# A change to a kernel

A Trainium2 kernel in raw Bass. Each change is traced through the code before it is run; then its result is given, and at the end why.

## The inputs

From the reference program:

~~~python
kernel_name = 'mk_hybrid_d1_jaxref_r4_33d7ad'
~~~

The reference program's inputs, by name, type and shape:

~~~text
L0_attn_a_x: float32 [8, 1024, 256]
L0_attn_a_wq: float32 [256, 256]
L0_attn_a_bq: float32 [256]
L0_attn_a_wk: float32 [256, 256]
L0_attn_a_bk: float32 [256]
L0_attn_a_wv: float32 [256, 256]
L0_attn_a_bv: float32 [256]
L0_attn_a_wo: float32 [256, 256]
L0_attn_a_bo: float32 [256]
L0_attn_a_w3d: float32 [3, 256]
L0_attn_a_b3d: float32 [3]
L0_attn_b_Wkqv: float32 [16, 256, 48]
L0_attn_b_bkqv: float32 [16, 48]
L0_ffn_W_r: float32 [256, 256]
L0_ffn_W_k: float32 [256, 256]
L0_ffn_W_v: float32 [256, 256]
L0_ffn_mu_r: float32 [256]
L0_ffn_mu_k: float32 [256]
~~~

## The kernel

This version passes the check below. Parts that the changes do not touch are left out, as marked.

~~~python
from contextlib import ExitStack
import concourse.bass as bass
from concourse import mybir
F32 = mybir.dt.float32
BF16 = mybir.dt.bfloat16
ALU = mybir.AluOpType
ACT = mybir.ActivationFunctionType
AX = mybir.AxisListType
P = 128
B, S, C = 8, 1024, 256
H, HD = 16, 16
NT = S // P
NC = C // P
HALF = S // 2
TPH = HALF // P
GH = 4
# ... lines 17 to 27 left out
K_SLOTS = (HI, MID, LO, HI, MID, HI)
Q_SLOTS = (HI, HI, HI, MID, MID, LO)
KROWS = HD * len(K_SLOTS)
SROWS = KROWS + 2
MAX_BANKS, EXP_BANKS = 3, 2
STACKS = 3
# ... lines 34 to 37 left out
KEY_PIECES = [(kt, P * kt, HALF) for kt in range(TPH)] + \
             [(kt, max(HALF, P * kt), S) for kt in range(NT)]
DIAGONAL = [q0 == P * kt for kt, q0, _ in KEY_PIECES]
NTH_DIAGONAL = [sum(DIAGONAL[:m]) for m in range(len(KEY_PIECES))]
# ... lines 42 to 44 left out
NP = len(KEY_PIECES)
# ... lines 46 to 50 left out
P1_AT = [sum(S - P * j for j in range(kt)) for kt in range(NT)]
P1_COLS = sum(S - P * j for j in range(NT))
def bass_hybrid(nc, x, wq, bq, wk, bk, wv, bv, wo, bo, w3d, b3d, wkqv, bkqv, w_r, w_k, w_v,
                mu_r, mu_k, out):
    parts_dram = nc.dram_tensor("parts_dram", [B, 2, NHT, 3, HD, H8, S], BF16, kind="Internal").ap()
    nc.disable_value_cache = True
    with ExitStack() as ctx:
# ... lines 58 to 66 left out
        o_bank = psum("o_bank")
# ... lines 68 to 81 left out
        xb = sb("xb", [P, NT, C])
# ... lines 83 to 105 left out
        ks = [sb(f"ks{r}", [SROWS, GH, S], BF16) for r in range(STACKS)]
        qs = [sb(f"qs{r}", [SROWS, GH, S], BF16) for r in range(STACKS)]
# ... lines 108 to 113 left out
        on = sb("on", [P, TPH, GH, HD])
# ... lines 115 to 125 left out
        raw_loaded, rows_loaded, cleared, consts_ready, rows_ready, bv_spread, weights_ready = (
            sem(n) for n in ("raw_loaded", "rows_loaded", "cleared", "consts_ready", "rows_ready",
# ... lines 128 to 132 left out
        STAGES = ("att1", "ffn2", "proj3", "ffn4")
# ... lines 134 to 143 left out
        FF = ("ffn2", "ffn4")
        diff_done, xr_ready, xk_ready, k_full, r_full, kr_ready, ka_ready, rexp_done, rlog_done, th_ready, v_full, tm_ready, x_added = (
            {s: sem(f"{s}_{n}") for s in FF} for n in (
# ... lines 147 to 150 left out
                             "v3_full", "v3_ready"))
        part_stored = [sem(f"part_stored{k}") for k in range(2)]
        stack_ready = [sem(f"stack_ready{r}") for r in range(STACKS)]
        max_full, max_free, c_step, negmax_ready, negmaxT_full, negmaxT_ready, crow_ready = (
            sem(n) for n in ("max_full", "max_free", "c_step", "negmax_ready", "negmaxT_full",
                             "negmaxT_ready", "crow_ready"))
        s_full, exp_done, sel_done, pv_done, ot_ready, on_full, rsum_done, on_ready, xb_added = (
            sem(n) for n in ("s_full", "exp_done", "sel_done", "pv_done", "ot_ready",
                             "on_full", "rsum_done", "on_ready", "xb_added"))
        o_full = [sem(f"o_full{h}") for h in range(2)]
        third_ready = sem("third_ready")
        rows_of_ones = sem("rows_of_ones")
        stats_seen, p1_seen, exp_seen, scores_seen = (
# ... lines 164 to 169 stand in the diff
            dve = nc.vector
            def statistics(h):
                base = 6 * n + 3 * h
                ready(h)
                for t in range(TPH):
                    last = dve.bn_stats(st[:, t, :], src[:, TPH * h + t, :])
                last.then_inc(ln_step[s], 1)
                dve.wait_ge(ln_step[s], base + 1).then_inc(stats_seen, 1)
                for t in range(TPH):
                    last = dve.bn_aggr(mv[:, t, :], st[:, t, :])
                last.then_inc(ln_step[s], 1)
                dve.wait_ge(ln_step[s], base + 2)
                dve.tensor_scalar(var_eps[:, :], mv[:, :, 1], EPS, None, ALU.add).then_inc(ln_step[s], 1)
            def apply(h):
                dve.wait_ge(rstd_ready[s], 2 * n + h + 1)
                if h == 1:
                    dve.wait_ge(tr_full[s], 4 * n + 2)
                for t in range(TPH):
                    last = dve.tensor_scalar(dst[:, t, :], src[:, TPH * h + t, :], mv[:, t, 0:1],
                                             rstd[:, t:t + 1], ALU.subtract, ALU.mult)
                last.then_inc(xh_ready[s], 1)
            return statistics, apply
# ... lines 192 to 197 stand in the diff
            statistics(1)
            yield
            yield
            apply(1)
            yield
        def dve_att1(n):
            dve = nc.vector
            def loaded(h):
                dve.wait_ge(x_loaded[h], 16 * n + 16)
            def values(t):
                dve.wait_ge(v1_full, 8 * n + t + 1)
                dve.tensor_tensor(vp[:, t, 0:C + 3], side[t % 2][:, 0:C + 3], bias_vp[:, :],
                                  ALU.add).then_inc(vp_ready, 1)
# ... lines 211 to 215 left out
            def distance(p):
                kt, q0, q1 = KEY_PIECES[p]
                w = q1 - q0
                dve.wait_ge(sum_ready, NP * n + p + 1)
                dve.wait_ge(third_ready, NP * n + p + 1)
                dve.scalar_tensor_tensor(out=sq[:, p % 2, 0, 0:w], in0=sq[:, p % 2, 0, 0:w],
                                         scalar=TINY, in1=sq[:, p % 2, 2, 0:w],
                                         op0=ALU.max, op1=ALU.add).then_inc(dist2_ready, 1)
            def residual(t):
                dve.wait_ge(pv1_full, 8 * n + t + 1)
                dve.reciprocal(rinv1[:, t:t + 1], side[t % 2][:, ONE:ONE + 1]).then_inc(rinv_done, 1)
                dve.wait_ge(rinv_done, 8 * n + t + 1)
                dve.scalar_tensor_tensor(out=xa[:, t, :], in0=side[t % 2][:, 0:C],
                                         scalar=rinv1[:, t:t + 1], in1=xa[:, t, :],
                                         op0=ALU.mult, op1=ALU.add).then_inc(x1_done, 1)
# ... lines 231 to 236 stand in the diff
            values(0)
            values(1)
            yield
            values(2)
            values(3)
            negate(0)
            dve.wait_ge(xh_ready["att1"], 2 * n + 1)
            statistics(1)
            yield
            apply(1)
            yield
            yield
            values(4)
            values(5)
            yield
            values(6)
            values(7)
            negate(1)
            yield
            yield
            yield
            for p in range(NP + 2):
# ... lines 259 to 265 stand in the diff
        def dve_ffn(s, src, n, half=None, batch3=None):
            dve = nc.vector
            def ready(h):
                if s == "ffn2":
                    dve.wait_ge(x1_done, 8 * n + TPH * (h + 1))
                else:
                    dve.wait_ge(xb_added, 8 * n + 2 * (NG - 1) + h + 1)
            def mix(h):
                before = xtb[:, :, HALF * h:HALF * h + HALF]
                for dst, mu, done in ((xk, MUK, xk_ready), (xr, MUR, xr_ready)):
                    if h == 1:
                        dve.wait_ge((k_full if dst is xk else r_full)[s], 4 * n + 2)
                    for c in range(NC):
                        if dst is xk:
                            dve.wait_ge(diff_done[s], 4 * n + 2 * h + c + 1)
                        last = dve.scalar_tensor_tensor(
                            out=dst[:, c, :], in0=diff[:, c, :], scalar=cols[:, mu + c:mu + c + 1],
                            in1=before[:, c, :], op0=ALU.mult, op1=ALU.add)
                    last.then_inc(done[s], 1)
            def gate(h, j):
                if j == 0:
                    dve.wait_ge(xr_ready[s], 2 * n + (h + 1 if half is not None else 2))
                    if h == 1:
                        dve.wait_ge(x_added[s], 2 * n + 1)
                dve.wait_ge(th_ready[s], 4 * n + 2 * h + j + 1)
                dve.wait_ge(v_full[s], 4 * n + 2 * h + j + 1)
                dve.tensor_tensor(tm[:, 2 * j:2 * j + 2, :], th[:, 2 * j:2 * j + 2, :],
                                  side[j][:, :].rearrange("p (t c) -> p t c", c=C),
# ... lines 294 to 308 stand in the diff
                gate(half, 0)
                yield
                gate(half, 1)
                yield
                yield
                return
            yield from dve_normalise(s, src, xhb, n, ready)
            mix(0)
            yield
            for _ in range(4):
                yield
            mix(1)
            gate(0, 0)
# ... lines 322 to 324 left out
            for _ in range(4):
# ... lines 326 to 354 left out
        def dve_values3(n, jobs=range(4)):
            if n is None:
                return
            for j in jobs:
                nc.vector.wait_ge(v3_full, 4 * n + j + 1)
                for t in range(2):
                    last = nc.vector.tensor_tensor(
                        v3[:, 2 * j + t, :, 0:HD],
                        side[j % 2][:, C * t:C * (t + 1)].rearrange("p (h d) -> p h d", d=HD),
                        bv3[:, :, :], ALU.add)
                last.then_inc(v3_ready, 1)
# ... lines 366 to 370 left out
        def act_att1(n):
# ... lines 372 to 377 left out
            def square(p, c):
                if p >= NP:
                    return
                kt, q0, q1 = KEY_PIECES[p]
# ... lines 382 to 392 left out
            def transform(p, k):
                if not 0 <= p < NP:
                    return
                kt, q0, q1 = KEY_PIECES[p]
                w = q1 - q0
                d = sq[:, p % 2, 0, 0:w]
                at = P1_AT[kt] + q0 - P * kt
                if k == 0:
                    act.wait_ge(dist2_ready, NP * n + p + 1)
                    act.activation(d, d, ACT.Ln).then_inc(log_done, 1)
                elif k == 1:
                    act.wait_ge(log_done, NP * n + p + 1)
                    act.activation(d, d, ACT.Exp, scale=0.5).then_inc(dist_done, 1)
                else:
                    if p == 0:
                        act.wait_ge(pv1_full, 8 * n)
                    act.wait_ge(dist_done, NP * n + p + 1)
# ... lines 410 to 415 stand in the diff
            yield
            yield
            positions(0, 0)
            positions(1, 0)
            yield
            act_transposed("att1", xta, 0, n, 1)
            yield
            yield
            yield
            positions(2, 0)
            positions(0, 1)
            yield
            positions(1, 1)
            positions(2, 1)
            yield
            for p in range(NP + 2):
                square(p, 0)
                transform(p - 1, 0)
                square(p, 1)
# ... lines 435 to 444 stand in the diff
                if h == 1:
                    act.wait_ge(ka_ready[s], 4 * n + j + 1)
                act.activation(kr[:, j, :], side[j][:, :], ACT.Relu).then_inc(kr_ready[s], 1)
            def sigmoid(h, j, k):
                job = 4 * n + 2 * h + j + 1
                r = th[:, 2 * j:2 * j + 2, :]
                if k == 0:
                    if h == 1:
                        act.wait_ge(tm_ready[s], 4 * n + j + 1)
                    act.wait_ge(r_full[s], job)
                    act.activation(r, side[j][:, :].rearrange("p (t c) -> p t c", c=C),
                                   ACT.Exp, scale=-1.0).then_inc(rexp_done[s], 1)
                elif k == 1:
                    act.wait_ge(rexp_done[s], job)
                    act.activation(r, r, ACT.Ln, bias=1.0).then_inc(rlog_done[s], 1)
# ... lines 460 to 465 stand in the diff
            yield
            yield
            if half is None:
                act_transposed(s, xtb, 1, n, 1)
                yield
            for h in (range(2) if half is None else (half,)):
                for j in range(2):
                    relu_k(h, j)
                    yield
                sigmoid(h, 0, 0)
                yield
                sigmoid(h, 1, 0)
                sigmoid(h, 0, 1)
                yield
                sigmoid(h, 0, 2)
                sigmoid(h, 1, 1)
                yield
                sigmoid(h, 1, 2)
                yield
            if half is not None:
# ... lines 486 to 491 stand in the diff
            yield
            yield
            act_transposed("proj3", xta, 0, n, 1)
            yield
            for j in range(8):
                kq, ht = (j // NHT) % 2, j % NHT
                act.wait_ge(kq_full, 8 * n + j + 1)
                if j >= 2:
                    act.wait_ge(lo_done, 8 * n + j - 1)
                else:
                    act.wait_ge(lo_done, 8 * n)
                act.activation(x32[:, j % 2, :], side[j % 2][:, :], ACT.Identity,
                               bias=cols[:, BKQ + 2 * kq + ht:BKQ + 2 * kq + ht + 1]).then_inc(x32_ready, 1)
                yield
            yield
            yield
        def pool_rstd(s, n, h):
            nc.gpsimd.wait_ge(ln_step[s], 6 * n + 3 * h + 3)
            nc.gpsimd.tensor_tensor(rstd[:, :], var_eps[:, :], minus_half[:, :],
                                    ALU.pow).then_inc(rstd_ready[s], 1)
        def pool_att1(n):
            pool = nc.gpsimd
            def select(p):
                kt, q0, _ = KEY_PIECES[p]
                if not DIAGONAL[p]:
                    return
                block = p1[:, P1_AT[kt]:P1_AT[kt] + P]
                pool.wait_ge(p1_exp, NP * n + p + 1).then_inc(p1_seen, 1)
# ... lines 520 to 526 stand in the diff
                yield
            for p in range(NP + 2):
                if p >= 2:
                    select(p - 2)
                yield
                if p < NP:
                    w = KEY_PIECES[p][2] - KEY_PIECES[p][1]
# ... lines 534 to 542 stand in the diff
                    pool.wait_ge(xr_ready[s], 2 * n + 1)
                    if half is not None:
                        pool.wait_ge(x_added[s], 2 * n + 1)
                for c in range(NC):
                    pool.wait_ge(xt_ready[s], 4 * n + 2 * h + c + 1)
                    pool.tensor_tensor(diff[:, c, :], xtb[:, c, 1 + HALF * h:1 + HALF * (h + 1)],
                                       xtb[:, c, HALF * h:HALF * (h + 1)],
                                       ALU.subtract).then_inc(diff_done[s], 1)
            def square_k(h, j):
                pool.wait_ge(kr_ready[s], 4 * n + 2 * h + j + 1)
                pool.tensor_tensor(ka[:, j, :], kr[:, j, :], kr[:, j, :],
                                   ALU.mult).then_inc(ka_ready[s], 1)
            def add(h):
                pool.wait_ge(tm_ready[s], 4 * n + 2 * h + 2)
                x_half = src[:, TPH * h:TPH * (h + 1), :]
                pool.tensor_tensor(x_half, x_half, tm[:, :, :], ALU.add).then_inc(x_added[s], 1)
            def add_pair(h, j):
                pool.wait_ge(tm_ready[s], 4 * n + 2 * h + j + 1)
                pair = src[:, TPH * h + 2 * j:TPH * h + 2 * j + 2, :]
                last = pool.tensor_tensor(pair, pair, tm[:, 2 * j:2 * j + 2, :], ALU.add)
# ... lines 563 to 571 stand in the diff
                yield
                square_k(half, 0)
                yield
                square_k(half, 1)
                yield
# ... lines 577 to 587 stand in the diff
            difference(0)
            yield
            yield
            yield
            square_k(0, 0)
            yield
            square_k(0, 1)
            yield
            difference(1)
            yield
            yield
            yield
            add(0)
            yield
            square_k(1, 0)
            yield
            square_k(1, 1)
            yield
            yield
            yield
            add_pair(1, 0)
            add_pair(1, 1)
# ... lines 610 to 615 stand in the diff
            yield
            yield
            yield
            yield
            for j in range(8):
                nc.gpsimd.wait_ge(mid_done, 8 * n + j + 1)
                nc.gpsimd.tensor_tensor(parts[:, j % 2, LO, :], x32[:, j % 2, :], parts[:, j % 2, MID, :],
                                        ALU.subtract).then_inc(lo_done, 1)
                yield
            yield
        def sp_att1(n):
            if isinstance(n, int) and n < 2:
                for h in range(2):
                    sp_load(n, h)
# ... lines 630 to 636 stand in the diff
                nc.sync.wait_ge(lo_done, 8 * n + j + 1)
                nc.sync.dma_start(
                    parts_dram[n, kq, ht].rearrange("r d h n -> (d h) r n")[:, :, HALF * h:HALF * (h + 1)],
                    parts[:, j % 2, :, :]).then_inc(part_stored[j % 2], 16)
                yield
            for g in ((0, 1, 2) if isinstance(n, int) and n == 0 else (1, 2)):
                sp_stack(n, g)
            yield
        def sp_load(n, h):
            if not (isinstance(n, int) and n == 0):
                nc.sync.wait_ge(xb_copied[h], 16 * n)
                nc.sync.wait_ge(xh_ready["proj3"], 2 * n)
            nc.sync.dma_start(xa[:, TPH * h:TPH * (h + 1), :],
                              x_tok[n][:, TPH * h:TPH * (h + 1), :]).then_inc(x_loaded[h], 16)
        def sp_copy(n, h):
# ... lines 652 to 654 left out
            nc.sync.dma_start(xb[:, TPH * h:TPH * (h + 1), :], xa[:, TPH * h:TPH * (h + 1), :]
                              ).then_inc(xb_copied[h], 16)
        def sp_store(n, h):
            nc.sync.wait_ge(x_added["ffn4"], 2 * n + h + 1)
            nc.sync.dma_start(out_tok[n][:, TPH * h:TPH * (h + 1), :], xb[:, TPH * h:TPH * (h + 1), :]
                              ).then_inc(out_stored[h], 16)
        def sp_stack(n, g):
# ... lines 662 to 669 left out
            src = parts_dram[n]
            def copy(to, kq, slot, part, count):
                nc.sync.dma_start(
                    to[HD * slot:HD * (slot + count), :, :],
                    src[kq, ht, part:part + count].rearrange("r d h n -> (r d) h n")[:, h0:h0 + GH, :]
                ).then_inc(stack_ready[r], 16)
            copy(ks[r], 0, 0, HI, 3)
            copy(ks[r], 0, 3, HI, 2)
            copy(ks[r], 0, 5, HI, 1)
# ... lines 679 to 681 left out
        def side_job(k, taken, value):
            if emptied[k] is not None:
# ... lines 684 to 686 left out
        def pe_transposed(s, src, n, h):
            nc.tensor.wait_ge(xh_ready[s], 2 * n + h + 1)
            for c in range(NC):
                bank = side_job(c, xt_ready[s], 4 * n + 2 * h + c + 1)
                for t in range(TPH):
                    mm = nc.tensor.transpose(bank[:, P * t:P * (t + 1)], src[:, t, P * c:P * (c + 1)],
                                             ident[:, :])
                mm.then_inc(tr_full[s], 1)
        def pe_att1(n):
# ... lines 696 to 708 left out
                    mm = pe.transpose(bank[:, P * t:P * (t + 1)],
                                      vp[:, TPH * h + t, POS + c:POS + c + 1].to_broadcast([P, P]),
                                      ident[:, :])
                mm.then_inc(pb_full, 1)
            def attend(t):
                m = t + 1 if t < TPH else TPH + t + 1
                pe.wait_ge(p1_exp, NP * n + m)
                pe.wait_ge(p1_sel, NT * n + t + 1)
                bank = side_job(t % 2, x1_done, 8 * n + t + 1)
                for kt in range(t + 1):
                    at = P1_AT[kt] + P * (t - kt)
                    mm = pe.matmul(bank[:, 0:VC], p1[:, at:at + P], vp[:, kt, :],
                                   start=(kt == 0), stop=(kt == t))
# ... lines 722 to 727 stand in the diff
                if pair:
                    for t in pair:
                        values(t)
                else:
                    positions(0, 0)
                    positions(1, 0)
                    yield
                    pe_transposed("att1", xha, n, 1)
                yield
            positions(2, 0)
            positions(0, 1)
            yield
            positions(1, 1)
            positions(2, 1)
            yield
            for p in range(NP + 2):
# ... lines 744 to 750 stand in the diff
            def keys(h, j):
                pe.wait_ge(xk_ready[s], 2 * n + h + 1)
                bank = side_job(j, kr_ready[s], 4 * n + 2 * h + j + 1)
                for c in range(NC):
                    mm = pe.matmul(bank[:, :], wkT[:, c, P * j:P * (j + 1)], xk[:, c, :],
                                   start=(c == 0), stop=(c == NC - 1))
                mm.then_inc(k_full[s], 1)
            def pair(h, j, lhs, rhs, full, taken):
                bank = side_job(j, taken, 4 * n + 2 * h + j + 1)
                for t in range(2):
                    at = P * (2 * j + t)
                    for c in range(NC):
                        mm = pe.matmul(bank[:, C * t:C * (t + 1)], lhs[:, c, at:at + P], rhs[:, c, :],
                                       start=(c == 0), stop=(c == NC - 1))
                mm.then_inc(full, 1)
            def receptance(h, j):
                pe.wait_ge(xr_ready[s], 2 * n + h + 1)
                pair(h, j, xr, wrT, r_full[s], rexp_done[s])
# ... lines 769 to 781 stand in the diff
                yield
            for h in (range(2) if half is None else (half,)):
                for product in (keys, receptance, values):
                    for j in range(2):
                        product(h, j)
                        yield
            if half is not None:
# ... lines 789 to 794 stand in the diff
            yield
            yield
            pe_transposed("proj3", xha, n, 1)
            yield
            for j in range(8):
                h, kq, ht = j // 4, (j // NHT) % 2, j % NHT
                pe.wait_ge(xt_ready["proj3"], 4 * n + 2 * h + 2)
                bank = side_job(j % 2, x32_ready, 8 * n + j + 1)
                for c in range(NC):
                    mm = pe.matmul(bank[:, :], wkq[:, c, kq, ht, :, :], xta[:, c, HALF * h:HALF * (h + 1)],
                                   start=(c == 0), stop=(c == NC - 1))
                mm.then_inc(kq_full, 1)
                yield
            yield
            yield
        def pe_values3(n, jobs=range(4)):
            if n is None:
                return
            for j in jobs:
                bank = side_job(j % 2, v3_ready, 4 * n + j + 1)
                for t in range(2):
                    at = P * (2 * j + t)
                    for c in range(NC):
                        mm = nc.tensor.matmul(bank[:, C * t:C * (t + 1)], xta[:, c, at:at + P],
                                              wv3[:, c, :, :], start=(c == 0), stop=(c == NC - 1))
                mm.then_inc(v3_full, 1)
# ... lines 821 to 826 left out
        def pe_att3(i, t, s):
# ... lines 828 to 836 left out
            for j in heads:
                if t < NG * NP:
# ... lines 839 to 843 left out
                    pe.matmul(max_bank[k % MAX_BANKS][:, 0:k1 - k0], qs[r][0:KROWS, j, P * tile:P * (tile + 1)],
                              ks[r][0:KROWS, j, k0:k1], start=True, stop=True).then_inc(max_full, 1)
                if 0 <= e < NG * NP:
                    g, m = divmod(e, NP)
                    kt, q0, q1 = KEY_PIECES[m]
# ... lines 849 to 851 left out
                    pe.matmul(exp_bank[k % EXP_BANKS][:, 0:q1 - q0], ks[r][:, j, P * kt:P * (kt + 1)],
                              qs[r][:, j, q0:q1], start=True, stop=True).then_inc(s_full, 1)
            if s == 1 and 1 <= e <= NG * NP:
                g, m = divmod(e - 1, NP)
                kt, q0, q1 = KEY_PIECES[m]
# ... lines 857 to 862 left out
                for j in range(GH):
                    mm = pe.matmul(o_bank[32 * j:32 * j + VW, q0 - HALF * h:q1 - HALF * h],
# ... lines 865 to 867 left out
        def pe_rows3(i, t, s):
            pe = nc.tensor
            g = negmax_group(t, s)
            if g is not None:
# ... lines 872 to 877 left out
            for h in range(2):
                g = output_group(t, s, h)
                if g is not None:
# ... lines 881 to 885 left out
        def act_att3(i, t, s):
            act = nc.scalar
            e = t - LEAD
            if 0 <= e < NG * NP:
                m = e % NP
                kt, q0, q1 = KEY_PIECES[m]
# ... lines 892 to 900 left out
            for h, at in ((0, TPH + 1), (1, NP + 1)):
                if e >= at and (e - at) % NP == 0 and (e - at) // NP < NG:
# ... lines 903 to 905 left out
                    act.activation(ot[:, h, :], o_bank[:, :], ACT.Copy).then_inc(ot_ready, 1)
        def dve_att3(i, t, s):
            dve = nc.vector
            if t < NG * NP:
# ... lines 910 to 914 left out
                for j in range(2 * s, 2 * s + 2):
                    k = GH * t + j
                    dve.wait_ge(max_full, GH * NG * NP * i + k + 1).then_inc(scores_seen, 1)
                    if k1 == P * (tile + 1):
                        dve.tensor_tensor_reduce(max_bank[k % MAX_BANKS][:, 0:w], max_bank[k % MAX_BANKS][:, 0:w],
                                                 mask[:, HALF - w:HALF], 1.0, LOWEST, ALU.add, ALU.max,
# ... lines 921 to 936 left out
        def dve_rows3(i, t, s):
            dve = nc.vector
            g = negmax_group(t, s)
            if g is not None:
# ... lines 941 to 946 left out
            for h in range(2):
                g = output_group(t, s, h)
                if g is not None:
# ... lines 950 to 959 left out
        def pool_att3(i, t, s):
# ... lines 961 to 967 left out
        def pool_rows3(i, t, s):
            pool = nc.gpsimd
            for h in range(2):
                g = output_group(t, s, h)
                if g is not None:
                    pool.wait_ge(on_ready, 8 * i + 2 * g + h + 1)
                    pool.wait_ge(xb_copied[h], 16 * i + 16)
                    x_half = xb[:, TPH * h:TPH * (h + 1), GH * HD * g:GH * HD * (g + 1)]
                    pool.tensor_tensor(x_half, x_half, on[:, :, :, :].rearrange("p t j d -> p t (j d)"),
                                       ALU.add).then_inc(xb_added, 1)
        def sp_rows3(i, t, s):
            g = negmax_group(t, s)
            if g is not None:
                r = STACK_OF[g]
                nc.sync.wait_ge(negmaxT_ready, NG * i + g + 1)
                for c in range(2):
                    nc.sync.dma_start(qs[r][KROWS + c:KROWS + c + 1, :, :], neg_maxT[:, c, :]
# ... lines 985 to 987 left out
        def chain(*stages):
            for stage in stages:
                yield from stage
        def run(chunks):
            for _ in chunks:
                pass
        def has_rows(u):
            t, s = divmod(u, 2)
            return negmax_group(t, s) is not None or any(output_group(t, s, h) is not None for h in range(2))
        def places(front, back):
            free = [u for u in range(2 * SLOTS) if not has_rows(u)]
            dense = [u for u in free if u < DENSE][:front]
            rest, sparse = [u for u in free if u < BACK][len(dense):], front - len(dense)
            return dense + [rest[len(rest) * k // sparse] for k in range(sparse)] + \
                [u for u in free if u >= BACK][:back]
        def attend_with(att, rows, i, chunks, front, back, is_pe):
            at = places(front, back)
            assert len(at) == len(set(at)) == front + back and max(at) < 2 * SLOTS - 1
            for u in range(2 * SLOTS):
                t, s = divmod(u, 2)
                att(i, t, s)
                if not is_pe and u - 1 in at:
                    next(chunks)
# ... lines 1011 to 1017 stand in the diff
            def attend(i, chunks, front):
                attend_with(att, rows, i, chunks, front, N_HALF_FFN, enter is not None)
            run(before(0))
            run(first(0))
            attend(0, chain(before(1), ffn4(0, 0)), N_BEFORE)
            run(first(1))
            with eng.Fori(0, B - 2) as r:
# ... lines 1025 to 1035 stand in the diff
            yield
        def idle(n):
# ... lines 1038 to 1044 stand in the diff
        def _(sp):
            for k, w in enumerate((wv, wo, w_r, w_k, w_v)):
                sp.dma_start(raw[:, k, :, :], w.rearrange("(a p) c -> p a c", p=P)).then_inc(raw_loaded, 16)
            sp.dma_start(raw3d, w3d).then_inc(raw_loaded, 16)
            for a in range(NC):
                sp.dma_start(raw_kqv[:, a, :, :],
                             wkqv[:, P * a:P * (a + 1), :].rearrange("h c f -> c h f")).then_inc(raw_loaded, 16)
            for row, v in ((bv_row, bv), (mur_row, mu_r), (muk_row, mu_k)):
                sp.dma_start(row, v.rearrange("(a n) -> a n", a=1)).then_inc(rows_loaded, 16)
            sp.dma_start(rows[:, 3 * C:3 * C + H * 48],
                         bkqv.rearrange("(a h) f -> a (h f)", a=1)).then_inc(rows_loaded, 16)
            sp.dma_start(bo_all, bo.rearrange("(a n) -> a n", a=1).to_broadcast([P, C])).then_inc(rows_loaded, 16)
            sp.dma_start(bias_vp[:, C:C + 3],
# ... lines 1058 to 1060 left out
            def before(n):
                return chain(sp_att1(n), no_ffn(n), sp_proj3(n))
# ... lines 1063 to 1069 left out
            def last(n):
                for h in range(2):
                    sp_store(n, h)
                    if not (isinstance(n, int) and n == B - 1):
                        sp_copy(n + 1, h)
                    if not isinstance(n, int):
                        sp_load(n + 2, h)
                for _ in range(N_LAST):
                    yield
            schedule(sp, lambda i, t, s: None, sp_rows3, before, first, no_ffn, last)
            for h in range(2):
                sp.wait_ge(out_stored[h], 16 * B)
        @block.gpsimd
        def _(pool):
            pool.memset(ident[:, :], 0.0).then_inc(cleared, 1)
            pool.memset(identb[:, :], 0.0).then_inc(cleared, 1)
            pool.memset(mask[:, :], 0.0).then_inc(cleared, 1)
            pool.wait_ge(cleared, 3)
            for m in (ident, identb):
                pool.affine_select(out=m[:, :], in_=m[:, :], compare_op=ALU.not_equal, fill=1.0, base=0,
                                   pattern=[[-1, P]], channel_multiplier=1).then_inc(consts_ready, 1)
            tail = mask[:, HALF - P:HALF]
            pool.affine_select(out=tail, in_=tail, compare_op=ALU.is_ge, fill=LOWEST, base=0,
                               pattern=[[-1, P]], channel_multiplier=1).then_inc(consts_ready, 1)
            pool.memset(minus_half[:, :], -0.5).then_inc(consts_ready, 1)
# ... lines 1095 to 1105 stand in the diff
                return chain(act_att1(n), act_ffn("ffn2", n), act_proj3(n))
# ... lines 1107 to 1118 stand in the diff
                dve.tensor_copy(bkq_row[:, q, :, :, :],
                                kqv_row[:, :, :, HD * q:HD * (q + 1)].rearrange("p t h d -> p t d h")
                                ).then_inc(rows_ready, 1)
            kqv = raw_kqv.rearrange("p a (t h) f -> p a t h f", t=NHT)
            for a in range(NC):
                for q in range(2):
                    for t in range(NHT):
                        dve.tensor_copy(wkq[:, a, q, t, :, :],
                                        kqv[:, a, t, :, HD * q:HD * (q + 1)].rearrange("p h d -> p d h"))
            dve.tensor_copy(wv3[:, :, :, :], raw_kqv[:, :, :, 2 * HD:3 * HD])
            job = 0
            for dst in (wvp, wrT, wkT, wvT):
                for a in range(NC):
# ... lines 1132 to 1149 left out
            dve.tensor_tensor(bias_vp[:, 0:C], side[job % 2][:, 0:C], bo_all, ALU.add).then_inc(setup_taken, 1)
# ... lines 1151 to 1157 left out
            dve.wait_ge(consts_ready, 7)
            def first(n):
                if isinstance(n, int) and n == 0:
                    dve_values3(0)
                yield
            def before(n):
                return chain(dve_att1(n), dve_ffn("ffn2", xa, n), dve_proj3(n))
            schedule(dve, dve_att3, dve_rows3, before, first,
                     lambda n, h, batch3=None: dve_ffn("ffn4", xb, n, h, batch3), idle)
        @block.tensor
        def _(pe):
            pe.wait_ge(consts_ready, 2)
# ... lines 1170 to 1189 left out
            for a in range(NC):
                mm = pe.transpose(bank[:, 3 * a:3 * (a + 1)], raw3d[:, P * a:P * (a + 1)], ident[0:3, 0:3])
            mm.then_inc(setup_full, 1)
            pe.wait_ge(bv_spread, 3)
            bank = setup_job()
            for a in range(NC):
                mm = pe.matmul(bank[:, 0:C], bv_wide[:, a, :], wvp[:, a, 0:C], start=(a == 0), stop=(a == NC - 1))
            mm.then_inc(setup_full, 1)
            for c in range(NC):
                bank = setup_job()
                for a in range(NC):
                    mm = pe.matmul(bank[:, 0:C], raw[:, 0, a, P * c:P * (c + 1)], wvp[:, a, 0:C],
                                   start=(a == 0), stop=(a == NC - 1))
# ... lines 1203 to 1209 stand in the diff
                yield
            def enter(n):
                emptied[0] = (tm_ready["ffn4"], 4 * n - 3)
                emptied[1] = (on_ready, 8 * n)
            def before(n):
                return chain(pe_att1(n), pe_ffn("ffn2", n), pe_proj3(n))
            schedule(pe, pe_att3, pe_rows3, before, first, lambda n, h, batch3=None: pe_ffn("ffn4", n, h, batch3), idle, enter)
_INS = ['L0_attn_a_x', 'L0_attn_a_wq', 'L0_attn_a_bq', 'L0_attn_a_wk', 'L0_attn_a_bk', 'L0_attn_a_wv',
        'L0_attn_a_bv', 'L0_attn_a_wo', 'L0_attn_a_bo', 'L0_attn_a_w3d', 'L0_attn_a_b3d',
        'L0_attn_b_Wkqv', 'L0_attn_b_bkqv', 'L0_ffn_W_r', 'L0_ffn_W_k', 'L0_ffn_W_v', 'L0_ffn_mu_r',
        'L0_ffn_mu_k']
_OUTS = [((B, S, C), 'float32')]
def kernel(**inputs):
# ... lines 1223 to 1238 left out
~~~

## The check

Each version is built for the chip and then run in the instruction-level simulator with its race detector on. The run must end, and the outputs must be finite and agree with the reference within bounds. A version can fail by a data race, a semaphore race, a deadlock, NaN or inf, wrong values, a read of memory that it has not written, or a refusal by the build. The simulator fills memory that was never written with NaN and refuses most reads of bytes that still belong to an earlier tile.

## Change 1, to the kernel above

~~~diff
--- before.py
+++ after.py
@@ -164,6 +164,8 @@
             sem(name) for name in ("stats_seen", "p1_seen", "exp_seen", "scores_seen"))
         x_tok = x.rearrange("b (t p) c -> b p t c", p=P)
         out_tok = out.rearrange("b (t p) c -> b p t c", p=P)
+        def is_wide(p):
+            return p < NP and KEY_PIECES[p][2] - KEY_PIECES[p][1] > 2 * P
         def summed_after(p):
             return [t for t in range(NT) if (t if t < TPH else TPH + t) == p - 2]
         def normaliser(s, src, dst, n, ready):
@@ -192,6 +194,7 @@
         def dve_normalise(s, src, dst, n, ready):
             statistics, apply = normaliser(s, src, dst, n, ready)
             statistics(0)
+            yield
             yield
             apply(0)
             nc.vector.wait_ge(xh_ready[s], 2 * n + 1)
@@ -231,6 +234,7 @@
             statistics, apply = normaliser("att1", xa, xha, n, loaded)
             statistics(0)
             yield
+            yield
             apply(0)
             yield
             yield
@@ -259,7 +263,8 @@
                 yield
                 for t in summed_after(p):
                     residual(t)
-                yield
+                if is_wide(p):
+                    yield
                 if p < NP:
                     distance(p)
                 yield
@@ -294,15 +299,17 @@
                                   ALU.mult).then_inc(tm_ready[s], 1)
             if half is not None:
                 statistics, apply = normaliser(s, src, xhb, n, ready)
+                if batch3 is not None:
+                    dve_values3(batch3, [0, 1])
+                    yield
+                    dve_values3(batch3, [2, 3])
                 statistics(half)
-                dve_values3(batch3, [0])
+                yield
                 yield
                 apply(half)
-                dve_values3(batch3, [1])
                 yield
                 yield
                 mix(half)
-                dve_values3(batch3, [2, 3])
                 yield
                 for _ in range(4):
                     yield
@@ -410,6 +417,7 @@
                     act.activation(p1[:, at:at + w], d, ACT.Exp, scale=-SCALE).then_inc(p1_exp, 1)
             yield
             yield
+            yield
             act.wait_ge(v3_full, 4 * n)
             act_transposed("att1", xta, 0, n, 0)
             yield
@@ -435,10 +443,11 @@
                 yield
                 transform(p - 1, 1)
                 square(p, 2)
-                yield
+                if is_wide(p):
+                    yield
                 transform(p - 1, 2)
                 yield
-        def act_ffn(s, n, half=None):
+        def act_ffn(s, n, half=None, batch3=None):
             act = nc.scalar
             def relu_k(h, j):
                 act.wait_ge(k_full[s], 4 * n + 2 * h + j + 1)
@@ -460,6 +469,9 @@
                 else:
                     act.wait_ge(rlog_done[s], job)
                     act.activation(r, r, ACT.Exp, scale=-1.0).then_inc(th_ready[s], 1)
+            if batch3 is not None:
+                yield
+            yield
             yield
             yield
             act_transposed(s, xtb, 1, n, half or 0)
@@ -486,6 +498,7 @@
                 yield
         def act_proj3(n):
             act = nc.scalar
+            yield
             yield
             yield
             act_transposed("proj3", xta, 0, n, 0)
@@ -520,7 +533,7 @@
                 pool.affine_select(out=block, in_=block, compare_op=ALU.is_ge, fill=0.0, base=0,
                                    pattern=[[1, P]], channel_multiplier=-1).then_inc(p1_sel, 1)
             pool_rstd("att1", n, 0)
-            for _ in range(4):
+            for _ in range(5):
                 yield
             pool_rstd("att1", n, 1)
             for _ in range(7):
@@ -534,9 +547,10 @@
                     pool.wait_ge(sq_ready, NP * n + p + 1)
                     pool.tensor_tensor(sq[:, p % 2, 0, 0:w], sq[:, p % 2, 0, 0:w],
                                        sq[:, p % 2, 1, 0:w], ALU.add).then_inc(sum_ready, 1)
-                yield
-                yield
-        def pool_ffn(s, src, n, half=None):
+                if is_wide(p):
+                    yield
+                yield
+        def pool_ffn(s, src, n, half=None, batch3=None):
             pool = nc.gpsimd
             def difference(h):
                 if h == 1:
@@ -563,9 +577,12 @@
                 if j == 1:
                     last.then_inc(x_added[s], 1)
             if half is not None:
+                if batch3 is not None:
+                    yield
                 pool_rstd(s, n, half)
                 yield
                 yield
+                yield
                 difference(half)
                 yield
                 yield
@@ -577,11 +594,13 @@
                 yield
                 yield
                 yield
-                add(half)
+                add_pair(half, 0)
+                add_pair(half, 1)
                 yield
                 return
             pool_rstd(s, n, 0)
             yield
+            yield
             pool_rstd(s, n, 1)
             yield
             yield
@@ -610,6 +629,7 @@
             yield
         def pool_proj3(n):
             pool_rstd("proj3", n, 0)
+            yield
             yield
             pool_rstd("proj3", n, 1)
             yield
@@ -630,7 +650,7 @@
             for _ in range(N_ATT1):
                 yield
         def sp_proj3(n):
-            for _ in range(6):
+            for _ in range(7):
                 yield
             for j in range(8):
                 h, kq, ht = j // 4, (j // NHT) % 2, j % NHT
@@ -722,6 +742,7 @@
                 mm.then_inc(pv1_full, 1)
             yield
             yield
+            yield
             pe_transposed("att1", xha, n, 0)
             yield
             for pair in ((0, 1), (2, 3), None, (4, 5), (6, 7)):
@@ -744,7 +765,8 @@
                 yield
                 for t in summed_after(p):
                     attend(t)
-                yield
+                if is_wide(p):
+                    yield
                 yield
         def pe_ffn(s, n, half=None, batch3=None):
             pe = nc.tensor
@@ -769,13 +791,14 @@
             def values(h, j):
                 pe.wait_ge(ka_ready[s], 4 * n + 2 * h + 2)
                 pair(h, j, ka, wvT, v_full[s], tm_ready[s])
-            pe_values3(batch3, [0])
-            yield
-            pe_values3(batch3, [1])
-            yield
+            if batch3 is not None:
+                pe_values3(batch3, [0, 1])
+                yield
+                pe_values3(batch3, [2, 3])
+            for _ in range(3):
+                yield
             pe_transposed(s, xhb, n, half or 0)
             yield
-            pe_values3(batch3, [2, 3])
             yield
             if half is None:
                 pe_transposed(s, xhb, n, 1)
@@ -789,6 +812,7 @@
                 yield
         def pe_proj3(n):
             pe = nc.tensor
+            yield
             yield
             yield
             pe_transposed("proj3", xha, n, 0)
@@ -1011,7 +1035,8 @@
                 rows(i, t, s)
                 if is_pe and u in at:
                     next(chunks)
-        N_ATT1, N_FFN, N_HALF_FFN, N_PROJ3 = 11 + 3 * (NP + 2), 17, 11, 15
+        N_ATT1 = 12 + sum(3 if is_wide(p) else 2 for p in range(NP + 2))
+        N_FFN, N_HALF_FFN, N_PROJ3 = 18, 12, 16
         N_BEFORE = N_ATT1 + N_FFN + N_PROJ3
         N_LAST = 2
         def schedule(eng, att, rows, before, first, ffn4, last, enter=None):
@@ -1025,11 +1050,11 @@
                 if enter:
                     enter(r + 1)
                 attend(r + 1, chain(ffn4(r, 1, r + 1), last(r), before(r + 2), ffn4(r + 1, 0)),
-                       N_HALF_FFN + N_LAST + N_BEFORE)
+                       1 + N_HALF_FFN + N_LAST + N_BEFORE)
                 run(first(r + 2))
             if enter:
                 enter(B - 1)
-            attend(B - 1, chain(ffn4(B - 2, 1, B - 1), last(B - 2), ffn4(B - 1, 0)), N_HALF_FFN + N_LAST)
+            attend(B - 1, chain(ffn4(B - 2, 1, B - 1), last(B - 2), ffn4(B - 1, 0)), 1 + N_HALF_FFN + N_LAST)
             run(ffn4(B - 1, 1))
             run(last(B - 1))
         def nothing(n):
@@ -1038,7 +1063,7 @@
             for _ in range(N_LAST):
                 yield
         def no_ffn(n, half=None, batch3=None):
-            for _ in range(N_FFN if half is None else N_HALF_FFN):
+            for _ in range(N_FFN if half is None else N_HALF_FFN + (batch3 is not None)):
                 yield
         block = ctx.enter_context(nc.Block())
         @block.sync
@@ -1095,11 +1120,14 @@
             pool.memset(xtb[:, :, 0:1], 0.0).then_inc(consts_ready, 1)
             pool.memset(vp[:, :, ONE:ONE + 1], 1.0).then_inc(consts_ready, 1)
             pool.memset(v3[:, :, :, HD:VW], 1.0).then_inc(consts_ready, 1)
+            pool.wait_ge(consts_ready, 7)
+            for r in range(STACKS):
+                pool.memset(ks[r][KROWS:SROWS, :, :], 1.0).then_inc(rows_of_ones, 1)
             def before(n):
                 return chain(pool_att1(n), pool_ffn("ffn2", xa, n), pool_proj3(n))
-            pool.wait_ge(consts_ready, 7)
+            pool.wait_ge(rows_of_ones, STACKS)
             pool.wait_ge(weights_ready, 1)
-            schedule(pool, pool_att3, pool_rows3, before, nothing, lambda n, h, batch3=None: pool_ffn("ffn4", xb, n, h), idle)
+            schedule(pool, pool_att3, pool_rows3, before, nothing, lambda n, h, batch3=None: pool_ffn("ffn4", xb, n, h, batch3), idle)
         @block.scalar
         def _(act):
             def before(n):
@@ -1107,12 +1135,10 @@
             act.preload_act_table_set("natural_log_exp_and_others")
             act.wait_ge(weights_ready, 1)
             schedule(act, act_att3, lambda i, t, s: None, before, nothing,
-                     lambda n, h, batch3=None: act_ffn("ffn4", n, h), idle)
+                     lambda n, h, batch3=None: act_ffn("ffn4", n, h, batch3), idle)
         @block.vector
         def _(dve):
-            dve.memset(o_bank[:, :], 0.0).then_inc(rows_of_ones, 1)
-            for r in range(STACKS):
-                dve.memset(ks[r][KROWS:SROWS, :, :], 1.0).then_inc(rows_of_ones, 1)
+            dve.memset(o_bank[:, :], 0.0)
             dve.wait_ge(raw_loaded, 16 * 8)
             dve.wait_ge(rows_loaded, 16 * 7)
             for q in range(2):
@@ -1203,7 +1229,7 @@
                 mm.then_inc(setup_full, 1)
             pe.wait_ge(weights_ready, 1)
             pe.wait_ge(consts_ready, 7)
-            pe.wait_ge(rows_of_ones, 1 + STACKS)
+            pe.wait_ge(rows_of_ones, STACKS)
             def first(n):
                 if isinstance(n, int) and n == 0:
                     pe_values3(0)
~~~

### Trace

1. Hunks in order.
 - New `is_wide(p)`: pure Python over `KEY_PIECES`.
 - `dve_normalise` and `dve_att1`: one more yield between `statistics(0)` and `apply(0)`. Piece loops in DVE, ACT, Pool and PE: one of three yields only if wide.
 - `dve_ffn` half path: the `v3` jobs move in front of `statistics`. `act_ffn`/`pool_ffn` take `batch3`; extra yields in `act_att1`, `act_ffn`, `act_proj3`, Pool, SP and PE.
 - `pool_ffn`: `add(half)` becomes two `add_pair` calls (`tm`, `xb`, `x_added`). `pe_ffn`: `pe_values3` as [0,1],[2,3] up front (side banks, `xta`, `v3_full`).
 - Constants `N_*`, the two `1 +` fronts, `no_ffn`.
 - Setup: `ks` rows 96-97 are set by Pool; the `o_bank` memset loses its increment; `rows_of_ones` target 4 becomes 3.

2. Attention constant. Widths of the 12 pieces are 512,384,256,128,512,512,512,512,512,384,256,128. Wide means above 256: p = 0,1,4,5,6,7,8,9, eight of them. The loop runs p = 0..13, with 12 and 13 not wide because `p < NP` short-circuits. The sum is 8·3 + 6·2 = 36, so `N_ATT1` = 48.
 - DVE yields before the loop: 2+2+1+1+1+1+1+3 = 12. ACT: 3+1+2+1+3+1+1 = 12. Pool: 5+7. PE: 3+1+6+2 = 12. SP uses `N_ATT1`.
 - Loop bodies each give 3 or 2. Counts agree.

3. FFN and projection counts.
 - Full FFN, 18: ACT 3+2+1+12; PE 3+2+1+12; Pool 2+2+3+2+3+1+1+3+1 = 18. DVE's tail is partly left out, but its change is +1 through `dve_normalise`, matching +1 in the constant.
 - Half FFN, 12: ACT 3+2+6+1; PE 3+2+6+1; Pool 3+3+1+1+3+1; DVE 2+2+1+4+1+1+1. With `batch3`, each adds one, and `no_ffn` adds one.
 - Projection, 16: ACT 3+2+1+8+2, PE the same, Pool 2+1+4+8+1, SP 7+8+1, DVE +1 by the shared helper.
 - `N_BEFORE` = 82. Loop front is 1+12+2+82 = 97, back 12: total 109, where the old total was 98+11 = 109. No generator runs dry.

4. Do `places` and its assert still hold? `DENSE`, `BACK` and `SLOTS` stand in lines left out. The total is unchanged in the loop, but the back part needs one more slot, and the last batch's front grows from 13 to 15. Nothing printed shows a shortage; this stays an unseen margin.

5. Cross-engine chunk order. PE runs a chunk at the end of unit u; the others run it in u+1, after `att`. So a PE chunk may depend on earlier chunks only, while others may depend on the same PE chunk.
 - `att1`: statistics c1, `apply(0)` c3, PE transposes c4, ACT copies c4. Values 0,1 meet at c5. `statistics(1)` c6 with Pool rstd c6, `apply(1)` c7, PE transposes c8 with ACT c8. Values 4,5 at c9 on both.
 - Full FFN: `apply(0)` c3, transposes c4; Pool rstd 1 c3 beside `statistics(1)` c3; `apply(1)` c5, transposes c6 on PE and ACT; Pool difference c5, mix c6, keys c7.
 - Projection: transposes c4 and c6, first product c7, `lo_done` c8, SP first store c8. All aligned.

6. Half FFN with `batch3`. PE c1 does values3 0,1; DVE c1 takes them. PE c2 needs `v3_ready` 4n+1 and 4n+2, given by DVE c1 in a unit no later than PE's c2. DVE c2 takes 2,3 and runs statistics; Pool rstd c2; apply c4; PE transposes c5 with ACT c5; Pool difference c5; mix c6; keys c7, values c11 and c12; gates c11 and c12; Pool add c13; SP `last` c14. Each wait is met from an earlier or equal chunk.

7. Could an early `v3` write hit a reader of the previous batch? DVE writes after `v3_full`, and that matmul stands behind all older `v3` matmuls on PE. The Trainium skill (TensorE page) states that matmuls complete in program order, so the old reads are over. `xta` is rewritten only after `act.wait_ge(v3_full, 4 * n)`, after all four jobs.

8. `rstd`, `mv` and `var_eps` are single buffers. Outside the half path, Pool's second rstd waits for `ln_step` 6n+6, which DVE raises after `wait_ge(xh_ready[s], 2 * n + 1)`, so `apply(0)` has read them.

9. Narrow pieces, p = 2, 3, 10, 11. Pool A: `select(p-2)`. PE B: attend waits for p1_exp of piece p-2, done in iteration p-1, and for `p1_sel` from A. DVE B: residual, then distance. Distance waits for `sum_ready` (Pool B) and `third_ready` (ACT B); neither waits for DVE B in a printed line. ACT B now runs `transform(p-1,1)` then `transform(p-1,2)`, separated by `wait_ge(dist_done, …)`. The next A waits for `dist2_ready`, already placed.
 - `sq` slot reuse: `square(p,2)` overwrites the third of p-2, read by distance p-2; ACT waited for its `dist2_ready` in iteration p-1. Closed for the middle trip p=8 and for p=12, 13, where only transforms, selects, attends and residuals remain.

10. `add_pair(half, 0)` carries no increment. It waits for `tm_ready` 4n+2h+1, the second for +2, and only the second raises `x_added`. The GPSIMD page of the Trainium skill has each core start N+1 after its share of N, and completion needs all eight, so the later increment covers pair 0. The pairs are disjoint. `gate(1,0)` still waits for `x_added` 2n+1 before touching `tm`.

11. `ks` ones. Pool writes partitions 96-97, a legal SBUF target; SP fills rows 0-95. Increments: three, all Pool. PE waits for 3 before any use. `consts_ready` reaches exactly 7 by Pool itself (2+1+1+1+1+1), so the new wait does not block for ever.

12. `dve.memset(o_bank[:, :], 0.0)` no longer signals. Who orders it before PE's matmuls and ACT's full-bank read? It is the first DVE instruction, in a strict FIFO queue. PE, ACT and Pool all wait for `weights_ready` ≥ 1; its increment is in lines left out. DVE is the only compute engine not seen waiting for it, and the unsignalled `wkq` copies on DVE need the same cover before PE reads them. A DVE increment on a compute instruction later in that stream orders the memset too. ACT's own wait covers the rows between the 17-row strips.

13. SP `last` is at chunk 14 instead of 12, while `pool_rows3` waits for `xb_copied`. A cycle would need an output row before chunk 14. The first output row needs e ≥ 5, so t ≥ LEAD+5. `LEAD` and `DENSE` are left out; the small shift alone shows no cycle.

14. Weighing: no printed line produces a fault. The riskiest access is PE's write to `o_bank` after the unsignalled memset, closed by `pe.wait_ge(weights_ready, 1)` if DVE raises it, as step 12 infers. What remains is unseen slot constants (steps 4, 13), a possible assert or deadlock. The forecast is a pass.

Verdict before the run: it passes the check (chance of passing: 83 in 100).

### Result

The version passed the check.

## Why change 1 passed

A near version failed with a data race:

~~~text
RaceCondition: Serialization hazard (Pool instruction with Q7 core 0 writing SBUF partitions 96-111 then Pool instruction with Q7 core 6 writing SBUF partitions 96-111): the earlier instruction is Pool instruction #18 and engine Pool is only synchronized with Pool instructions through #15 when the current instruction issues; two Q7 cores both reading, or both writing, the same 16 SBUF partitions at the same time can corrupt data and hang the Pool engine (seen on trn2 hardware). Make the Pool engine wait for the earlier instruction's completion before it issues the current one.
Earlier instruction:
[cut]
~~~

From that version to this one:

~~~diff
--- before.py
+++ after.py
@@ -1126,4 +1126,5 @@
             def before(n):
                 return chain(pool_att1(n), pool_ffn("ffn2", xa, n), pool_proj3(n))
+            pool.wait_ge(rows_of_ones, STACKS)
             pool.wait_ge(weights_ready, 1)
             schedule(pool, pool_att3, pool_rows3, before, nothing, lambda n, h, batch3=None: pool_ffn("ffn4", xb, n, h, batch3), idle)
~~~

The fragile place is Pool's new setup work, `pool.memset(ks[r][KROWS:SROWS, :, :], 1.0)`. With `KROWS` = 96 the operand starts at partition 96. The Q7 cores are counted from there, so core 0 writes partitions 96 and 97. In an operand that starts at 0, core 6 serves 96-111. Pool's queue order does not order different cores; the Trainium skill's GPSIMD page says consecutive Pool instructions are no barrier between them. The message adds the deciding rule: two cores both writing, or both reading, the same 16 partitions need a completion wait.

Two waits bracket the memsets. `pool.wait_ge(consts_ready, 7)` now stands before them and covers the earlier full-height setup writes. `pool.wait_ge(rows_of_ones, STACKS)` stands after them. All three memsets share one start, so the same core does the writing in each.

The near version lacks only the second wait. Its message has core 0 of Pool #18 against a core 6 write, with Pool synchronized only through #15. Likely #18 is the last `ks` memset and the later write is the first `pool_rstd` into `rstd`; the message names neither. `pool.wait_ge(weights_ready, 1)` stood in both versions and did not order them. In the kernel before the change DVE wrote these rows, so Pool had no such pair.

On a chip. No chip run of this version is shown, and a pass in the simulator leaves that open.

The trace in hindsight. The forecast was right. The yield and slot counts of steps 2, 3 and 5 recount correctly: 36 + 12 = 48, 48 + 18 + 16 = 82, 97 + 12 = 109. Step 11 decided too little: it counted the `rows_of_ones` and `consts_ready` increments and called the partitions legal, but never asked which Q7 core writes partition 96, nor named Pool's own wait on `rows_of_ones`. Step 10 used the per-core rule for `add_pair` only. Steps 4, 12 and 13 rested on left-out lines (`DENSE`, `BACK`, `LEAD`, the increment of `weights_ready`). For the simulator the pass settles their doubts: the assert over the places held, the unsignalled `o_bank` memset raised no race, and no deadlock came.

To carry over. When setup writes move to Pool with an operand that does not start at partition 0, work out which Q7 core serves each 16-partition group, and look for a completion wait or an explicit drain on both sides wherever another Pool instruction, next to it or not, has a different core write that group.
